# A change to a kernel

A Trainium2 kernel in raw Bass. Each change is traced through the code before it is run; then its result is given, and at the end why.

## The inputs

From the reference program:

~~~python
kernel_name = 'mk_recurrent_d2_jaxref_r8_ce2b8d'
~~~

The reference program's inputs, by name, type and shape:

~~~text
L0_attn_x: float32 [4, 1024, 256]
L0_attn_Wq: float32 [256, 256]
L0_attn_bq: float32 [256]
L0_attn_Bq: float32 [16, 256]
L0_attn_Aq: float32 [256, 16]
L0_attn_Wk: float32 [256, 256]
L0_attn_bk: float32 [256]
L0_attn_Bk: float32 [16, 256]
L0_attn_Ak: float32 [256, 16]
L0_attn_Wv: float32 [256, 256]
L0_attn_bv: float32 [256]
L0_attn_Bv: float32 [16, 256]
L0_attn_Av: float32 [256, 16]
L0_attn_Wo: float32 [256, 256]
L0_attn_bo: float32 [256]
L0_attn_Bo: float32 [16, 256]
L0_attn_Ao: float32 [256, 16]
L0_ffn_gate_w: float32 [32, 256]
L0_ffn_gate_bias: float32 [32]
L0_ffn_fc1_w: float32 [128, 256]
L0_ffn_fc2_w: float32 [256, 128]
L0_ffn_w1: float32 [32, 128, 128]
L0_ffn_w2: float32 [32, 128, 128]
L0_ffn_shared_up_w: float32 [512, 256]
L0_ffn_shared_down_w: float32 [256, 512]
L1_attn_Wq: float32 [2048, 256]
L1_attn_Wk: float32 [2048, 256]
L1_attn_Wv: float32 [2048, 256]
L1_attn_Wo: float32 [256, 2048]
L1_attn_bo: float32 [256]
L1_ffn_w1: float32 [704, 256]
L1_ffn_w2: float32 [704, 256]
L1_ffn_w3: float32 [256, 704]
~~~

## The kernel

This version passes the check below. Parts that the changes do not touch are left out, as marked.

~~~python
from contextlib import ExitStack
import numpy as np
import concourse.bass as bass
from concourse import mybir
F32 = mybir.dt.float32
FR = mybir.dt.float32r
BF16 = mybir.dt.bfloat16
ALU = mybir.AluOpType
ACT = mybir.ActivationFunctionType
AX = mybir.AxisListType
B, L, D = 4, 1024, 256
NTOK = B * L
CH = 512
NCH = NTOK // CH
E = 32
H0, D0 = 16, 16
H1, D1 = 32, 64
FF = 704
EPS = 1e-5
class Chain:
    def __init__(self, sem):
        self.sem, self.n, self.ops = sem, 0, []
    def __call__(self, fn, *waits, inc=True):
        self.ops.append((fn, waits, self.sem if inc else None, 1))
        self.n += inc
        return (self.sem, self.n)
    def dma(self, slot, out, in_, *waits):
        slot.n += 16
        self.ops.append((lambda e: e.dma_start(out, in_), waits, slot.sem, 16))
        return (slot.sem, slot.n)
    def wait(self, *waits):
        self.ops.append((None, waits, None, 0))
    def play(self, eng):
        met = {}
        def need(w):
            if w is None:
                return
            if isinstance(w, list):
                for x in w:
                    need(x)
                return
            sem, value = w
            if met.get(id(sem), 0) < value:
                eng.wait_ge(sem, value)
                met[id(sem)] = value
        for fn, waits, sem, by in self.ops:
            for w in waits:
                need(w)
            if fn is not None:
                ins = fn(eng)
                if sem is not None:
                    ins.then_inc(sem, by)
class Slot:
    def __init__(self, sem):
        self.sem, self.n = sem, 0
class Buf:
    def __init__(self, ap, slot=None):
        self.ap, self.slot, self.free, self.ready = ap, slot, [], []
class Ring:
    def __init__(self, bufs):
        self.bufs, self.at = bufs, 0
    def take(self):
        b = self.bufs[self.at % len(self.bufs)]
        self.at += 1
        return b
class Phase:
    def __init__(self, nc, name):
        self.nc, self.name, self.ctx = nc, name, ExitStack()
        self.count = 0
    def __enter__(self):
        self.ctx.__enter__()
        self.T, self.V, self.S, self.G, self.Q = (
            Chain(self.sem(f"q{x}")) for x in ("pe", "ve", "ac", "po", "sp"))
        return self
    def sem(self, name):
        return self.ctx.enter_context(self.nc.semaphore(f"{self.name}_{name}"))
    def slot(self):
        self.count += 1
        return Slot(self.sem(f"d{self.count}"))
    def sb(self, name, shape, dt=F32):
        return self.ctx.enter_context(self.nc.sbuf_tensor(f"{self.name}_{name}", shape, dt))
    def ring(self, name, n, shape, dt=F32, dma=False):
        return Ring([Buf(self.sb(f"{name}{i}", shape, dt), self.slot() if dma else None) for i in range(n)])
    def play(self):
        with self.nc.Block() as block:
            for on, chain in ((block.sync, self.Q), (block.gpsimd, self.G), (block.scalar, self.S),
                              (block.tensor, self.T), (block.vector, self.V)):
                on(chain.play)
    def __exit__(self, *a):
        return self.ctx.__exit__(*a)
def mm(out, lhsT, rhs, start, stop):
    return lambda e: e.matmul(out, lhsT, rhs, start=start, stop=stop)
def act(out, in_, func, **kw):
    return lambda e: e.activation(out, in_, func, **kw)
def tt(out, a, b, op):
    return lambda e: e.tensor_tensor(out, a, b, op)
def ts(out, a, s1, s2, op0, op1=None):
    if op1 is None:
        return lambda e: e.tensor_scalar(out, a, s1, s2, op0)
    return lambda e: e.tensor_scalar(out, a, s1, s2, op0, op1)
def stt(out, a, s, b, op0, op1):
    return lambda e: e.scalar_tensor_tensor(out=out, in0=a, scalar=s, in1=b, op0=op0, op1=op1)
def copy(out, in_):
    return lambda e: e.tensor_copy(out, in_)
def spread(ap, axis, n):
    x = ap.unsqueeze(axis)
    shape = list(x.shape)
    shape[axis] = n
    return x.broadcast_to(shape)
def tr(out, in_, ident):
    return lambda e: e.transpose(out, in_, ident)
def mm3(T, out, lh, ll, rh, rl, first, last, *waits):
    T(mm(out, lh, rh, first, False), *waits, inc=False)
    T(mm(out, lh, rl, False, False), inc=False)
    return T(mm(out, ll, rh, False, last), inc=last)
def split(P, n, h, l, src, *waits):
    a = P.V(copy(h, src), *waits)
    return P.V(tt(l, src, h.bitcast(F32), ALU.subtract), a)
def setup(nc, A, M):
    with Phase(nc, "s") as P:
        T, V, S, Q = P.T, P.V, P.S, P.Q
# ... lines 122 to 172 left out
def norm(P, M, xt, n, out, st, *waits):
    V, G = P.V, P.G
# ... lines 175 to 180 left out
        ms.append(V(lambda e, i=i: e.bn_aggr(mv[:, i, :], stats[:, i, :]), ms[i]))
    a = V(ts(var[:, 0:n], mv[:, 0:n, 1], EPS, None, ALU.add), ms)
    a = G(tt(rstd[:, 0:n], var[:, 0:n], M["half"][:, 0:n], ALU.pow), a)
    done = []
    for i in range(n):
        done.append(V(ts(out[:, i, :], xt[:, i, :], mv[:, i, 0:1], rstd[:, i:i + 1], ALU.subtract, ALU.mult), a))
    st.free = done
    return done
def first_half(nc, A, M, X):
    with Phase(nc, "f") as P:
        T, V, S, G, Q = P.T, P.V, P.S, P.G, P.Q
        ps = M["ps"]
        ident = M["ident"]
# ... lines 194 to 227 left out
        front = {}
        def load(c):
            b = xts.take()
            b.ready = [Q.dma(b.slot, b.ap[:, :, :], x_t[c], b.free)]
            return b
        loaded = {0: load(0)}
        def do_front(c):
# ... lines 235 to 244 left out
            for k in range(2):
                pb = misc.take()
                for i in range(4):
                    m = T(tr(pb.ap[:, i * 128:(i + 1) * 128], xn.ap[:, i, k * 128:(k + 1) * 128], ident[:, :]),
                          ms, pb.free)
                used.append(m)
                a = S(act(xh.ap[:, k, :], pb.ap, ACT.Copy), m, xh.free)
                v = V(tt(xl.ap[:, k, :], pb.ap, xh.ap[:, k, :].bitcast(F32), ALU.subtract), a, xl.free)
                pb.free = [v]
                xr += [a, v]
# ... lines 255 to 259 left out
            sT = scT.take()
            a = S(act(sT.ap[:, :], pb.ap[0:E, :], ACT.Sigmoid), m, sT.free)
            pb.free = [a]
            pb = misc.take()
            for i in range(4):
                m = T(tr(pb.ap[:, i * E:(i + 1) * E], sT.ap[:, i * 128:(i + 1) * 128], ident[0:E, 0:E]), a, pb.free)
            sT.free = [m]
            sc = scs.take()
            v = V(copy(sc.ap[:, :, :], pb.ap[:, 0:4 * E].rearrange("p (i e) -> p i e", e=E)), m, sc.free)
            pb.free = [v]
            pb = misc.take()
# ... lines 271 to 273 left out
            lh, ll = xlh.take(), xll.take()
            a = S(act(lh.ap[:, :], pb.ap, ACT.Copy), m, lh.free)
            v2 = V(tt(ll.ap[:, :], pb.ap, lh.ap[:, :].bitcast(F32), ALU.subtract), a, ll.free)
            pb.free = [v2]
            lat = [a, v2]
            for n in range(2):
                for h in range(2):
# ... lines 281 to 285 left out
                    qf, r1, r2, aa = qfs.take(), r1s.take(), r2s.take(), aas.take()
                    a = S(act(qf.ap[:, :], pb.ap, ACT.Identity, bias=M["bqk"][:, n, h:h + 1]), m, qf.free)
                    pb.free = [a]
                    v1 = V(copy(aa.ap[:, 0, :], qf.ap[:, :]), a, aa.free)
                    g1 = G(tt(r1.ap[:, :], qf.ap[:, :], aa.ap[:, 0, :], ALU.subtract), v1, r1.free)
                    qf.free = [g1]
                    v3 = V(copy(aa.ap[:, 1, :], r1.ap[:, :]), g1)
                    g2 = G(tt(aa.ap[:, 2, :], r1.ap[:, :], aa.ap[:, 1, :], ALU.subtract), v3)
                    r1.free = [g2]
                    dst = X["qk"][n, :, h * 128:(h + 1) * 128, c * CH:(c + 1) * CH].rearrange("s p t -> p s t")
                    q = Q.dma(aa.slot, dst, aa.ap[:, :, :], v1, v3, g2)
                    aa.free = [q]
                    stores.append(q)
            for j in range(2):
# ... lines 300 to 312 left out
                pb.free = vm
                dst = X["v"][c * CH + j * 256:c * CH + (j + 1) * 256, :].rearrange("(i p) f -> p i f", p=128)
                q = Q.dma(va.slot, dst, va.ap[:, :, :, :].rearrange("p i h d -> p i (h d)"), vm, va.ready)
                va.free = [q]
                stores.append(q)
            cw = cws.take()
            g = gt
            m = V(tt(g["sb_"][:, :, :], sc.ap[:, :, :], spread(M["gbb"][:, :], 1, 4), ALU.add),
                  v, gate_free)
            tops = [V(lambda e, i=i, j=j: e.max(g["m8"][:, 4 * i + j, :], g["sb_"][:, i, 8 * j:8 * j + 8]),
                      m, gate_free) for i in range(4) for j in range(4)]
            m8 = g["m8"][:, :, :].rearrange("p (i j) s -> p i j s", j=4)
            a = V(tt(g["gs"][:, :, :], m8[:, :, :, 0], m8[:, :, :, 1], ALU.add), tops, gate_free)
            pairs = [(0, 1), (0, 2), (0, 3), (1, 2), (1, 3), (2, 3)]
            cs = [V(tt(g["cc"][:, :, n], g["gs"][:, :, i], g["gs"][:, :, j], ALU.is_ge), a, gate_free)
                  for n, (i, j) in enumerate(pairs)]
            C = lambda n: g["cc"][:, :, n]
            W = lambda n: g["wn"][:, :, n]
            a = V(tt(W(0), C(0), C(1), ALU.add), cs)
            wins = [V(tt(W(0), W(0), C(2), ALU.add), a)]
            a = V(tt(W(1), C(3), C(4), ALU.add))
            a = V(tt(W(1), W(1), C(0), ALU.subtract), a)
            wins.append(V(ts(W(1), W(1), 1.0, None, ALU.add), a))
            a = V(tt(W(2), C(5), C(1), ALU.subtract))
            a = V(tt(W(2), W(2), C(3), ALU.subtract), a)
            wins.append(V(ts(W(2), W(2), 2.0, None, ALU.add), a))
            a = V(tt(W(3), C(2), C(4), ALU.add))
# ... lines 340 to 343 left out
            gr = lambda k: g[k][:, :, :].rearrange("p i (j s) -> p i j s", s=8)
            a = V(tt(gr("mk"), gr("sb_"), spread(g["sel"][:, :, :], 3, 8), ALU.mult), a)
            a = V(tt(gr("mk2"), gr("mk"), spread(g["nb"][:, :, :], 3, 8), ALU.add), a, b_)
            ts8 = [V(lambda e, i=i: e.max(g["t8"][:, i, :], g["mk2"][:, i, :]), a) for i in range(4)]
            rps = [V(lambda e, i=i: e.match_replace(out=g["rp"][:, i, :], in_to_replace=g["t8"][:, i, :],
                                                    in_values=g["mk2"][:, i, :], imm_value=-3e38), ts8[i])
# ... lines 350 to 352 left out
            sc.free = [a]
            b_ = V(lambda e: e.tensor_reduce(g["sm"][:, :], g["ww"][:, :, :], AX.X, ALU.add), a)
            b_ = V(lambda e: e.reciprocal(g["rc"][:, :], g["sm"][:, :]), b_)
            a = V(stt(cw.ap[:, :, :], g["ww"][:, :, :], 2.5, spread(g["rc"][:, :], 2, E),
# ... lines 357 to 359 left out
        def do_body(c):
            xh, xl, xr, lh, ll, lat, cw, cwm = front.pop(c)
            hs = hss.take()
            hm = []
            for n in range(4):
# ... lines 365 to 369 left out
                rl = rls.take()
                a = S(act(rl.ap[:, :], pb.ap, ACT.Relu), m, rl.free)
                pb.free = [a]
                a = S(act(hs.ap[:, n, :], rl.ap[:, :], ACT.Square), a, hs.free)
                rl.free = [a]
                hm.append(a)
# ... lines 376 to 378 left out
            def up(e):
                pb = hb.take()
                m = mm3(T, pb.ap, M["w1_h"][:, e, :], M["w1_l"][:, e, :], lh.ap[:, :], ll.ap[:, :], True, True,
                        pb.free, lat)
                rl, sq = rls.take(), sqs.take()
                a = S(act(rl.ap[:, :], pb.ap, ACT.Relu), m, rl.free)
                pb.free = [a]
                a = S(act(sq.ap[:, :], rl.ap[:, :], ACT.Square), a, sq.free)
                rl.free = [a]
                sq.ready = [a]
                return sq, m
            def down(e, sq):
                pb = yb.take()
                for i in range(4):
                    m = T(mm(pb.ap[:, i * 128:(i + 1) * 128], sq.ap[:, i * 128:(i + 1) * 128], M["w2"][:, e, :],
                             True, True), sq.ready, pb.free)
                sq.free = [m]
                for i in range(4):
                    src = pb.ap[:, i * 128:(i + 1) * 128]
                    if e == 0:
                        ym[i] = V(ts(y.ap[:, i, :], src, cw.ap[:, i, e:e + 1], None, ALU.mult), m, cwm, y.free)
                    else:
                        ym[i] = V(stt(y.ap[:, i, :], src, cw.ap[:, i, e:e + 1], y.ap[:, i, :], ALU.mult, ALU.add),
                                  m, ym[i])
                pb.free = list(ym)
            nxt, m_up = up(0)
            for e in range(E):
                sq = nxt
                if e + 1 < E:
                    nxt, m_up = up(e + 1)
                down(e, sq)
            lh.free = ll.free = [m_up]
            cw.free = list(ym)
            pb = misc.take()
            for i in range(4):
                m = T(tr(pb.ap[:, i * 128:(i + 1) * 128], y.ap[:, i, :], ident[:, :]), ym, pb.free)
            y.free = [m]
            yT = yTs.take()
            a = S(act(yT.ap[:, :], pb.ap, ACT.Copy), m, yT.free)
            pb.free = [a]
            for j in range(2):
                pb = misc.take()
                for i in range(2):
                    t = slice((2 * j + i) * 128, (2 * j + i + 1) * 128)
                    o = pb.ap[:, i * 256:(i + 1) * 256]
                    for n in range(4):
                        T(mm(o, hs.ap[:, n, t], M["sdn"][:, n, :], n == 0, False), hm, pb.free, inc=False)
                    m = T(mm(o, yT.ap[:, t], M["fc2"][:, :], False, True), a)
                sg = sgs.take()
                p2 = pb.ap.rearrange("p (i d) -> p i d", d=256)
                s_ = S(act(sg.ap[:, :, :], p2, ACT.Sigmoid), m, sg.free)
                v = V(tt(M["g"][:, 4 * c + 2 * j:4 * c + 2 * j + 2, :], p2, sg.ap[:, :, :], ALU.mult), s_)
                sg.free = [v]
                pb.free = [v]
            hs.free = yT.free = [m]
        do_front(0)
        for c in range(NCH):
            if c + 1 < NCH:
                do_front(c + 1)
            do_body(c)
        Q.wait(*stores)
        P.play()
def first_attention(nc, A, M, X):
    QP = (0, 0, 1, 1, 0, 2)
    KP = (0, 1, 0, 1, 2, 0)
    KS, KX = 96, 99
    with Phase(nc, "a") as P:
        T, V, S, G, Q = P.T, P.V, P.S, P.G, P.Q
        ps, ident = M["ps"], M["ident"]
        sb_ = Ring([Buf(ps[:, i, :]) for i in (0, 1)])
        st_ = Ring([Buf(ps[:, i, :]) for i in (2, 3, 4, 5)])
        pv_ = Ring([Buf(ps[:, 6, :])])
        mi_ = Ring([Buf(ps[:, 7, :])])
        q6s = P.ring("q6", 3, [KX, 4, L], BF16, dma=True)
        k6s = P.ring("k6", 3, [KX, 4, L], BF16, dma=True)
        for b in q6s.bufs:
            b.slot2 = P.slot()
        vs = P.ring("v", 2, [128, 8, H0, 32], dma=True)
        pts = P.ring("pt", 8, [128, CH])
        mxs = P.ring("mx", 2, [128, 32, 2])
        nms = P.ring("nm", 2, [128, 32])
        n3s = P.ring("n3", 2, [32, 3, 128], BF16)
        nrs = P.ring("nr", 2, [32, 2, 128])
        oTs = P.ring("oT", 2, [128, 4, L])
        rcs = P.ring("rc", 2, [128, 16])
        avs = P.ring("av", 2, [128, 256])
        aTs = P.ring("aT", 2, [128, 2, 128])
        s1s = P.ring("s1", 2, [128, 256])
        s2s = P.ring("s2", 2, [128, 256])
        xbs = P.ring("xb", 3, [128, 256], dma=True)
        ones = [V(lambda e, b=b: e.memset(b.ap[KS:KX, :, :], 1.0)) for b in k6s.bufs]
        units = [(b, g) for b in range(B) for g in range(4)]
        vbuf = {}
        def load(u):
            b, g = units[u]
            q6, k6 = q6s.take(), k6s.take()
            for n, (buf, parts) in enumerate(((q6, QP), (k6, KP))):
                for r, s in enumerate(parts):
                    src = X["qk"][n, s, g * 64:(g + 1) * 64, b * L:(b + 1) * L].rearrange("(h d) t -> d h t", d=16)
                    buf.ready = [Q.dma(buf.slot, buf.ap[r * 16:(r + 1) * 16, :, :], src, buf.free)]
            if g == 0:
                v = vs.take()
                v.ready = [Q.dma(v.slot, v.ap[:, :, :, :].rearrange("p i h d -> p i (h d)"),
                                 X["v"][b * L:(b + 1) * L, :].rearrange("(i p) f -> p i f", p=128), v.free)]
                vbuf[b] = v
            return q6, k6
        def maxima(q6, k6):
            mx, nm = mxs.take(), nms.take()
            got = []
            def piece(j, t, h):
                pb = sb_.take()
                m = T(mm(pb.ap, q6.ap[0:KS, j, t * 128:(t + 1) * 128], k6.ap[0:KS, j, h * CH:(h + 1) * CH],
                         True, True), q6.ready, k6.ready, pb.free)
                v = V(lambda e: e.tensor_reduce(mx.ap[:, j * 8 + t, h:h + 1], pb.ap, AX.X, ALU.max, negate=True),
                      m, mx.free)
                pb.free = [v]
                got.append(v)
                q6.s_read = [m]
            def rows():
                v = V(tt(nm.ap[:, :], mx.ap[:, :, 0], mx.ap[:, :, 1], ALU.min), got, nm.free)
                mx.free = [v]
                pb = mi_.take()
                m = T(tr(pb.ap[0:32, 0:128], nm.ap[:, :], ident[:, :]), v, pb.free)
                nm.free = [m]
                n3, nr = n3s.take(), nrs.take()
                p = pb.ap[0:32, 0:128]
                a = V(copy(n3.ap[:, 0, :], p), m, n3.free)
                b = V(tt(nr.ap[:, 0, :], p, n3.ap[:, 0, :], ALU.subtract), a, nr.free)
                pb.free = [b]
                a2 = V(copy(n3.ap[:, 1, :], nr.ap[:, 0, :]), b)
                a3 = V(tt(n3.ap[:, 2, :], nr.ap[:, 0, :], n3.ap[:, 1, :], ALU.subtract), a2)
                nr.free = [a3]
                for s in range(3):
                    dst = q6.ap[KS + s:KS + s + 1, :, :].rearrange("a j (t q) -> a (j t) q", q=128)
                    d = Q.dma(q6.slot2, dst, n3.ap[:, s, :], a, a2, a3, q6.free)
                n3.free = [d]
                q6.rows = [d]
            return [lambda j=j, t=t, h=h: piece(j, t, h) for j in range(4) for t in range(8) for h in range(2)], rows
        def finish(b, oT, ready):
            out = []
            def load_x(t):
                xb = xbs.take()
                xb.ready = [Q.dma(xb.slot, xb.ap[:, :], A["x"][b * L + t * 128:b * L + (t + 1) * 128, :], xb.free)]
                return xb
            hold = {}
            def one(t):
                hold[t] = [load_x(t)]
                pb = mi_.take()
                for g in range(4):
                    m = T(tr(pb.ap[:, g * 128:(g + 1) * 128], oT.ap[:, g, t * 128:(t + 1) * 128], ident[:, :]),
                          ready, pb.free)
                oT.free = [m]
                rc, av = rcs.take(), avs.take()
                p = pb.ap.rearrange("p (h r) -> p h r", r=32)
                v = V(lambda e: e.reciprocal(rc.ap[:, :], p[:, :, 16]), m, rc.free)
                v = V(tt(av.ap[:, :].rearrange("p (h d) -> p h d", d=16), p[:, :, 0:16],
                         spread(rc.ap[:, :], 2, 16), ALU.mult), v, av.free)
                pb.free = rc.free = [v]
                hold[t] += [av, v]
            def two(t):
                xb, av, v = hold[t]
                pb = mi_.take()
                for k in range(2):
                    m = T(tr(pb.ap[:, k * 128:(k + 1) * 128], av.ap[:, k * 128:(k + 1) * 128], ident[:, :]),
                          v, pb.free)
                av.free = [m]
                aT = aTs.take()
                a = S(act(aT.ap[:, :, :], pb.ap[:, 0:256].rearrange("p (k t) -> p k t", k=2), ACT.Copy), m, aT.free)
                pb.free = [a]
                hold[t] = [xb, aT, a]
            def three(t):
                xb, aT, a = hold.pop(t)
                pb = mi_.take()
                for k in range(2):
                    m = T(mm(pb.ap[:, 0:256], aT.ap[:, k, :], M["wo"][:, k, :], k == 0, k == 1), a, pb.free)
                aT.free = [m]
                s1, s2 = s1s.take(), s2s.take()
                gx = M["g"][:, b * 8 + t, :]
                v = V(tt(s1.ap[:, :], pb.ap[:, 0:256], M["bob"][:, :], ALU.add), m, s1.free)
                pb.free = [v]
                v = V(tt(s2.ap[:, :], s1.ap[:, :], gx, ALU.mult), v, s2.free)
                s1.free = [v]
                v = V(tt(gx, s2.ap[:, :], xb.ap[:, :], ALU.add), v, xb.ready)
                s2.free = xb.free = [v]
            for t in range(8):
                out += [lambda t=t: one(t), lambda t=t: two(t), lambda t=t: three(t)]
            return out
        def tasks(u, q6, k6, oT, ahead, side):
            b, g = units[u]
            v = vbuf[b]
            n_a = len(ahead)
            steps = [(h, c) for h in range(2) for c in range(8)]
            held = {}
            done = []
            def scores(i, j):
                h, c = steps[i]
                pb = st_.take()
                m = T(mm(pb.ap, k6.ap[:, j, c * 128:(c + 1) * 128], q6.ap[:, j, h * CH:(h + 1) * CH], True, True),
                      q6.rows, k6.ready, ones, pb.free)
                pt = pts.take()
                a = S(act(pt.ap[:, :], pb.ap, ACT.Exp), m, pt.free)
                pb.free = [a]
                pt.ready = [a]
                held[i, j] = pt
                return m
            for j in range(4):
                scores(0, j)
            for i in range(16):
                h, c = steps[i]
                for j in range(4):
                    if i + 1 < 16:
                        last = scores(i + 1, j)
                    for _ in range(n_a * (4 * i + j + 1) // 64 - n_a * (4 * i + j) // 64):
                        ahead.pop(0)()
                if c == 0:
                    po = pv_.take()
                for j in range(4):
                    pt = held.pop((i, j))
                    m = T(mm(po.ap[32 * j:32 * j + 32, :], v.ap[:, c, 4 * g + j, :], pt.ap[:, :], c == 0, c == 7),
                          pt.ready, v.ready, po.free)
                    pt.free = [m]
                if c == 7:
                    a = S(act(oT.ap[:, g, h * CH:(h + 1) * CH], po.ap, ACT.Copy), m, oT.free)
                    po.free = [a]
                    done.append(a)
                if side:
                    side.pop(0)()
            q6.free = k6.free = [last]
            v.free = [m]
            return done
        cur = load(0)
        nxt = load(1)
        pieces, rows = maxima(*cur)
        for p in pieces:
            p()
        rows()
        side = []
        oT, ready = oTs.take(), []
        for u, (b, g) in enumerate(units):
            if u + 2 < len(units):
                after = load(u + 2)
            pieces, rows = maxima(*nxt) if u + 1 < len(units) else ([], None)
            ready += tasks(u, *cur, oT, pieces, side)
            if rows:
                rows()
            if g == 3:
                while side:
                    side.pop(0)()
                side = finish(b, oT, ready)
                oT, ready = oTs.take(), []
            if u + 1 < len(units):
                cur, nxt = nxt, after
        while side:
            side.pop(0)()
        P.play()
def gate_network(nc, A, M, X):
    with Phase(nc, "n") as P:
        T, V, S, G, Q = P.T, P.V, P.S, P.G, P.Q
        ps, ident = M["ps"], M["ident"]
        fq = [P.sb(f"fq{i}", [128, 2, 768], FR) for i in range(2)]
        f3 = P.sb("f3", [128, 6, 256])
        raw = [P.sb(f"raw{i}", [128, 2, 768]) for i in range(2)] + [P.sb("raw3", [128, 6, 256])]
        neg = [P.sb(f"neg{i}", [128, 1536]) for i in range(3)]
        one = P.sb("one", [128, 128])
        gam = P.sb("gam", [128, 3])
        thr = P.sb("thr", [128, 2, 3])
        sl = [P.slot() for _ in range(4)]
        q = [V(lambda e, i=i: e.memset(raw[i][:, :, 704:768], 0.0)) for i in range(2)]
        q.append(V(lambda e: e.memset(raw[2][:, 5, :], 0.0)))
        mo = V(lambda e: e.memset(one[:, :], 1.0))
        ld = []
        for i, n in enumerate(("f1T", "f2T")):
            ld.append(Q.dma(sl[i], raw[i][:, :, 0:704], A[n].rearrange("(c p) o -> p c o", p=128)))
        Q.dma(sl[2], raw[2][:, 0:5, :], A["f3T"][0:640, :].rearrange("(c p) o -> p c o", p=128))
        ld.append(Q.dma(sl[2], raw[2][0:64, 5, :], A["f3T"][640:704, :], q[2]))
        sums = [V(lambda e, i=i: e.tensor_reduce(gam[:, i:i + 1], raw[i][:, :, :], AX.XY, ALU.add,
                                                 apply_absolute_value=True), ld[i], q[i]) for i in range(3)]
        m = T(mm(ps[:, 0, 0:3], one[:, :], gam[:, :], True, True), sums, mo)
        a = V(ts(thr[:, 0, :], ps[:, 0, 0:3], 1.0 / (FF * D), 1e-8, ALU.mult, ALU.add), m)
        b_ = V(ts(thr[:, 1, :], thr[:, 0, :], -0.5, None, ALU.mult), a)
        a = V(ts(thr[:, 0, :], thr[:, 0, :], 0.5, None, ALU.mult), a)
        wq = []
        for i in range(3):
            w = raw[i][:, :, :].rearrange("p a b -> p (a b)")
            o = (fq[i] if i < 2 else f3)[:, :, :].rearrange("p a b -> p (a b)")
            n = V(ts(neg[i][:, :], w, thr[:, 1, i:i + 1], None, ALU.is_lt), b_)
            wq.append(V(stt(o, w, thr[:, 0, i:i + 1], neg[i][:, :], ALU.is_gt, ALU.subtract), n, a))
        misc = Ring([Buf(ps[:, i, :]) for i in (1, 2)])
        ab = Ring([Buf(ps[:, i, :]) for i in (3, 4, 5, 6)])
        fb = Ring([Buf(ps[:, i, :]) for i in (7, 0)])
        sts = Ring([Buf((P.sb(f"st{i}", [128, 4, 6]), P.sb(f"mv{i}", [128, 4, 2]), P.sb(f"va{i}", [128, 4]),
                         P.sb(f"rs{i}", [128, 4]))) for i in range(2)])
        xns = P.ring("xn", 2, [128, 4, 256])
        xTh = P.ring("xTh", 2, [128, 2, CH], FR, dma=True)
        xTl = P.ring("xTl", 2, [128, 2, CH], FR, dma=True)
        sgs = P.ring("sg", 3, [128, CH])
        hds = P.ring("hd", 2, [128, 6, CH])
        gqs = P.ring("gq", 2, [128, 2, 256], dma=True)
        x1s = [P.slot() for _ in range(4)]
# ... lines 678 to 680 left out
        def do_front(c):
# ... lines 682 to 686 left out
            for k in range(2):
                pb = misc.take()
                for i in range(4):
                    m = T(tr(pb.ap[:, i * 128:(i + 1) * 128], xn.ap[:, i, k * 128:(k + 1) * 128], ident[:, :]),
                          ms, pb.free)
                used.append(m)
                a = S(act(xh.ap[:, k, :], pb.ap, ACT.Copy), m, xh.free)
                v = V(tt(xl.ap[:, k, :], pb.ap, xh.ap[:, k, :].bitcast(F32), ALU.subtract), a, xl.free)
                pb.free = [v]
                xr += [a, v]
            xn.free = used
            for s, x in ((0, xh), (1, xl)):
                x.store = Q.dma(x.slot, X["xT"][s, :, :, c * CH:(c + 1) * CH].rearrange("k p t -> p k t"),
                                x.ap[:, :, :].bitcast(F32), xr)
                stores.append(x.store)
            front[c] = (xh, xl, xr)
        def do_body(c):
            xh, xl, xr = front.pop(c)
            hd = hds.take()
            hm = []
            for n in range(6):
                o = slice(n * 128, (n + 1) * 128)
                pa = []
                for f in range(2):
                    pb = ab.take()
                    for k in range(2):
                        T(mm(pb.ap, fq[f][:, k, o], xh.ap[:, k, :], k == 0, False), xr, wq, pb.free, inc=False)
                        m = T(mm(pb.ap, fq[f][:, k, o], xl.ap[:, k, :], False, k == 1), inc=k == 1)
                    pa.append((pb, m))
                sg = sgs.take()
                a = S(act(sg.ap[:, :], pa[0][0].ap, ACT.Sigmoid), pa[0][1], sg.free)
                pa[0][0].free = [a]
                v = V(tt(hd.ap[:, n, :], pa[1][0].ap, sg.ap[:, :], ALU.mult), a, pa[1][1], hd.free)
# ... lines 720 to 723 left out
        def do_tail(c, hd, hm):
            for j in range(2):
                pb = fb.take()
                for i in range(2):
                    t = slice((2 * j + i) * 128, (2 * j + i + 1) * 128)
                    for n in range(6):
                        m = T(mm(pb.ap[:, i * 256:(i + 1) * 256], hd.ap[:, n, t], f3[:, n, :], n == 0, n == 5),
                              hm, pb.free)
                sg, gq = sgs.take(), gqs.take()
                a = S(act(sg.ap[:, :], pb.ap, ACT.Sigmoid), m, sg.free)
                v = V(tt(gq.ap[:, :, :].rearrange("p i d -> p (i d)"), pb.ap, sg.ap[:, :], ALU.mult), a, gq.free)
                pb.free = sg.free = [v]
                r = c * CH + j * 256
                gq.free = [Q.dma(gq.slot, X["g2"][r:r + 256, :].rearrange("(i p) d -> p i d", p=128),
                                 gq.ap[:, :, :], v)]
# ... lines 739 to 752 left out
def second_attention(nc, A, M, X, out):
    NP = H1 // 2
    NQ = L // 128
    with Phase(nc, "b") as P:
        T, V, S, G, Q = P.T, P.V, P.S, P.G, P.Q
        ps, ident = M["ps"], M["ident"]
        bank = [Buf(ps[:, i, :]) for i in range(8)]
        s_ = Ring(bank[0:3])
        pj = Ring(bank[3:5])
        t_ = Ring(bank[5:7])
        o_ = Ring(bank[7:8])
        cos, sin = P.sb("cos", [128, L]), P.sb("sin", [128, L])
        bob = P.sb("bob", [128, 256])
        maskf = P.sb("maskf", [128, 128])
        mask = P.sb("mask", [128, 128], BF16)
        identb = P.sb("identb", [128, 128], BF16)
        xThl = Ring([Buf((P.sb(f"xh{i}", [128, 2, L], FR), P.sb(f"xl{i}", [128, 2, L], FR)), P.slot())
                     for i in range(2)])
        raws = P.ring("raw", 2, [128, 2, 256], dma=True)
# ... lines 772 to 781 left out
        pps = P.ring("pp", 5, [128, 2, 256])
        pts = P.ring("pt", 5, [128, 4, 128])
        gps = P.ring("gp", 4, [128, L])
        oT = P.sb("oT", [128, NP // 2, L])
        oT_free = [[[], []] for _ in range(NP // 2)]
        wos = P.ring("wo", 1, [128, NP // 2, 256], dma=True)
        sac = P.sb("sac", [128, NQ, 256])
        nms = P.ring("nm", 8, [128, 2])
        sms = P.ring("sm", 8, [128, 2])
        rcs = P.ring("rc", 8, [128, 2])
# ... lines 792 to 799 left out
        mc = Q.dma(c0, bob[:, :], A["bo1"].partition_broadcast(128))
        mk = [V(copy(mask[:, :], maskf[:, :]), mc), V(copy(identb[:, :], ident[:, :]))]
        for b in kds.bufs:
            b.ready = [V(lambda e, b=b: e.memset(b.ap[0:64, 1, :], 0.0)),
                       V(lambda e, b=b: e.memset(b.ap[64:128, 0, :], 0.0))]
        for b in pps.bufs:
            b.ready = [G(lambda e, b=b: e.memset(b.ap[:, :, 0:64], 0.0))]
        stores = []
        w_qk = {n: A[f"W1{n}T"].rearrange("(c p) o -> p c o", p=128) for n in "qkv"}
        wo_t = A["W1oT"].rearrange("(n p) o -> p n o", p=128)
        def load_x(b):
            x = xThl.take()
            for s in range(2):
                x.ready = [Q.dma(x.slot, x.ap[s][:, :, :].bitcast(F32),
                                 X["xT"][s, :, :, b * L:(b + 1) * L].rearrange("k p t -> p k t"), x.free)]
            return x
        def load_w(p, with_v):
# ... lines 817 to 821 left out
            a = G(ts(h.ap[:, :, :], r.ap[:, :, :], 1.0, 1.0, ALU.mult, ALU.mult), a, h.free)
            a2 = G(tt(l.ap[:, :, :], r.ap[:, :, :], h.ap[:, :, :].bitcast(F32), ALU.subtract), a, l.free)
            r.free = [a2]
            h.ready = l.ready = [a, a2]
            vw = None
            if with_v:
# ... lines 828 to 830 left out
                a = G(ts(vh.ap[:, :, :], r.ap[:, :, :], 1.0, 1.0, ALU.mult, ALU.mult), m, vh.free)
                a2 = G(tt(vl.ap[:, :, :], r.ap[:, :, :], vh.ap[:, :, :].bitcast(F32), ALU.subtract), a, vl.free)
                r.free = [a2]
                vh.ready = [a, a2]
                vw = (vh, vl)
            return h, l, vw
        def project(x, w, p, res):
            h, l, vw = w
            xh, xl = x.ap
            out = []
            def qk(n, f, half):
                pb = pj.take()
                o = slice(n * 128, (n + 1) * 128)
                t = slice(half * CH, (half + 1) * CH)
                for k in range(2):
                    m = mm3(T, pb.ap, h.ap[:, k, o], l.ap[:, k, o], xh[:, k, t], xl[:, k, t], k == 0, k == 1,
                            x.ready, h.ready, pb.free)
                a = S(act(f.ap[:, t], pb.ap, ACT.Copy), m, f.free)
                pb.free = [a]
                f.got.append(a)
                h.free = l.free = x.used = [m]
            def turn(f):
                rt = rts.take()
                for i in range(4):
                    j = i ^ 1
                    rt.ready = [Q.dma(rt.slot, rt.ap[32 * i:32 * i + 32, :], f.ap[32 * j:32 * j + 32, :],
                                      f.got, rt.free)]
                f.rt = rt
            def rope(n, f):
                rt = f.rt
                g = G(tt(rt.ap[:, :], rt.ap[:, :], sin[:, :], ALU.mult), rt.ready)
                v = V(tt(f.ap[:, :], f.ap[:, :], cos[:, :], ALU.mult), rt.ready, mc)
                f.add = [g, v]
# ... lines 864 to 909 left out
        def local_unit(b, p, i, res):
# ... lines 911 to 930 left out
            def second():
                rc, sm, pp = rcs.take(), u.sm, u.pp
                v = V(lambda e: e.reciprocal(rc.ap[:, :], sm.ap[:, :]), u.es, rc.free)
                sm.free = [v]
                u.norm = [G(ts(pp.ap[:, h, 256 - n:256], pp.ap[:, h, 256 - n:256], rc.ap[:, h:h + 1], 1.0,
                               ALU.mult, ALU.mult), v) for h in range(2)]
                rc.free = u.norm
# ... lines 938 to 967 left out
            return u
        def evac(p, half, po, m):
            sl = p % (NP // 2)
            a = S(act(oT[:, sl, half * CH:(half + 1) * CH], po.ap, ACT.Copy), m, oT_free[sl][half])
            po.free = [a]
            oT_ready[sl] = oT_ready.get(sl, []) + [a]
# ... lines 974 to 999 left out
            def second():
                rc, sm, pp = rcs.take(), u.sm, u.pp
                v = V(lambda e: e.reciprocal(rc.ap[:, 0:1], sm.ap[:, 0:1]), u.es, rc.free)
                sm.free = [v]
                u.norm = [G(ts(pp.ap[:, 0:n], pp.ap[:, 0:n], rc.ap[:, 0:1], 1.0, ALU.mult, ALU.mult), v)]
                rc.free = u.norm
# ... lines 1006 to 1037 left out
        global_unit.turn = 0
        oT_ready = {}
        def outputs(b, half):
            wo = wos.take()
            wo.ready = [Q.dma(wo.slot, wo.ap[:, :, :], wo_t[:, half * 8:half * 8 + 8, :], wo.free)]
# ... lines 1043 to 1045 left out
            last = []
            def piece(t):
                if half:
                    gx = gxs.take()
                    r = slice(b * L + t * 128, b * L + (t + 1) * 128)
                    Q.dma(gx.slot, gx.ap[:, 0, :], X["g2"][r, :], gx.free)
                    gm = Q.dma(gx.slot, gx.ap[:, 1, :], X["x1"][r, :], gx.free)
                pb = pj.take()
                for n in range(8):
                    m = T(mm(pb.ap[:, 0:256], oT[:, n, t * 128:(t + 1) * 128], wo.ap[:, n, :], n == 0, n == 7),
                          ready, wo.ready, pb.free)
                for n in range(8):
                    oT_free[n][t // 4] = [m]
                wo.free = [m]
                if not half:
                    v = V(tt(sac[:, t, :], pb.ap[:, 0:256], bob[:, :], ALU.add), m, mc, sac_free.get(t))
                    pb.free = [v]
                    sac_ready[t] = v
                    return
                s1, s2, fo = s1s.take(), s2s.take(), fos.take()
                v = V(tt(s1.ap[:, :], pb.ap[:, 0:256], sac[:, t, :], ALU.add), m, sac_ready[t], s1.free)
                pb.free = [v]
                sac_free[t] = v
                v = V(tt(s2.ap[:, :], s1.ap[:, :], gx.ap[:, 0, :], ALU.mult), v, gm, s2.free)
                s1.free = [v]
                v = V(tt(fo.ap[:, :], s2.ap[:, :], gx.ap[:, 1, :], ALU.add), v, fo.free)
                s2.free = gx.free = [v]
                fo.free = [Q.dma(fo.slot, out_d[r, :], fo.ap[:, :], v)]
                stores.append(fo.free[0])
# ... lines 1075 to 1082 left out
        for piece in project(x, w, 0, res):
# ... lines 1084 to 1087 left out
        side = []
        def step(unit, more):
            if unit is not None:
                unit.stages[0]()
            pipe.insert(0, unit)
            for f in more:
                f()
            for at, stage in ((1, 1), (3, 2), (4, 3)):
                if len(pipe) > at and pipe[at] is not None:
                    pipe[at].stages[stage]()
            del pipe[5:]
# ... lines 1099 to 1139 left out
def build(nc, A, out):
    X = {
        "qk": nc.dram_tensor("qk_parts", [2, 3, 256, NTOK], BF16).ap(),
        "v": nc.dram_tensor("v_rows", [NTOK, H0 * 32], F32).ap(),
        "xT": nc.dram_tensor("xT_parts", [2, 2, 128, NTOK], F32).ap(),
        "x1": nc.dram_tensor("x1_rows", [NTOK, D], F32).ap(),
        "g2": nc.dram_tensor("g2_rows", [NTOK, D], F32).ap(),
    }
    with ExitStack() as ctx:
        def sb(name, shape, dt=F32):
            return ctx.enter_context(nc.sbuf_tensor(name, shape, dt))
        M = {
            "ps": ctx.enter_context(nc.psum_tensor("ps", [128, 8, 512], F32)),
            "ident": sb("ident", [128, 128]),
            "half": sb("half", [128, 8]),
        }
        with ExitStack() as c0:
            M["g"] = c0.enter_context(nc.sbuf_tensor("g", [128, 32, 256], F32))
            M["wo"] = c0.enter_context(nc.sbuf_tensor("wo", [128, 2, 256], F32))
            M["bob"] = c0.enter_context(nc.sbuf_tensor("bob", [128, 256], F32))
            with ExitStack() as c1:
                def sb1(name, shape, dt=F32):
                    return c1.enter_context(nc.sbuf_tensor(name, shape, dt))
# ... lines 1163 to 1183 left out
def dump(nc, M, out):
    with Phase(nc, "z") as P:
        sl = P.slot()
        P.Q.wait(P.Q.dma(sl, out.rearrange("(n p) d -> p n d", p=128), M["g"][:, :, :]))
        P.play()
STOP = 0
def layout(inputs):
    def t(a):
        return np.ascontiguousarray(np.asarray(a).T)
# ... lines 1193 to 1224 left out
def kernel(**inputs):
    from concourse import bacc
    from concourse.bass_utils import run_bass_kernel_spmd
    nc = bacc.Bacc("TRN2", target_bir_lowering=False, num_devices=1)
    arrays, A = {}, {}
    for name, a in layout(inputs).items():
        arrays[f"in_{name}"] = a
        A[name] = nc.dram_tensor(f"in_{name}", a.shape, mybir.dt.from_np(a.dtype), kind="ExternalInput").ap()
    out = nc.dram_tensor("out_0", (NTOK, D), F32, kind="ExternalOutput").ap()
    build(nc, A, out)
    r = run_bass_kernel_spmd(nc, [arrays], core_ids=[0])
    return r.results[0]["out_0"].reshape(B, L, D)
~~~

## The check

Each version is built for the chip and then run in the instruction-level simulator with its race detector on. The run must end, and the outputs must be finite and agree with the reference within bounds. A version can fail by a data race, a semaphore race, a deadlock, NaN or inf, wrong values, a read of memory that it has not written, or a refusal by the build. The simulator fills memory that was never written with NaN and refuses most reads of bytes that still belong to an earlier tile.

## Change 1, to the kernel above

~~~diff
--- before.py
+++ after.py
@@ -445,20 +445,23 @@
     with Phase(nc, "a") as P:
         T, V, S, G, Q = P.T, P.V, P.S, P.G, P.Q
         ps, ident = M["ps"], M["ident"]
-        sb_ = Ring([Buf(ps[:, i, :]) for i in (0, 1)])
-        st_ = Ring([Buf(ps[:, i, :]) for i in (2, 3, 4, 5)])
-        pv_ = Ring([Buf(ps[:, 6, :])])
-        mi_ = Ring([Buf(ps[:, 7, :])])
-        q6s = P.ring("q6", 3, [KX, 4, L], BF16, dma=True)
+        sb_ = Ring([Buf(ps[:, i, :]) for i in (0, 1, 2)])
+        st_ = Ring([Buf(ps[:, i, :]) for i in (3, 4, 5)])
+        pv_ = [Buf(ps[:, i, :]) for i in (6, 7)]
+        turn = [1]
+        def spare():
+            return pv_[1 - turn[0]]
+        q6s = P.ring("q6", 3, [KX, 2, 4, CH], BF16, dma=True)
         k6s = P.ring("k6", 3, [KX, 4, L], BF16, dma=True)
         for b in q6s.bufs:
-            b.slot2 = P.slot()
+            b.slot2 = [P.slot(), P.slot()]
+            b.rows = [None, None]
         vs = P.ring("v", 2, [128, 8, H0, 32], dma=True)
         pts = P.ring("pt", 8, [128, CH])
-        mxs = P.ring("mx", 2, [128, 32, 2])
-        nms = P.ring("nm", 2, [128, 32])
-        n3s = P.ring("n3", 2, [32, 3, 128], BF16)
-        nrs = P.ring("nr", 2, [32, 2, 128])
+        mxs = P.ring("mx", 3, [128, 16, 2])
+        nms = P.ring("nm", 3, [128, 16])
+        n3s = P.ring("n3", 2, [16, 3, 128], BF16)
+        nrs = P.ring("nr", 2, [16, 128])
         oTs = P.ring("oT", 2, [128, 4, L])
         rcs = P.ring("rc", 2, [128, 16])
         avs = P.ring("av", 2, [128, 256])
@@ -475,46 +478,52 @@
             for n, (buf, parts) in enumerate(((q6, QP), (k6, KP))):
                 for r, s in enumerate(parts):
                     src = X["qk"][n, s, g * 64:(g + 1) * 64, b * L:(b + 1) * L].rearrange("(h d) t -> d h t", d=16)
-                    buf.ready = [Q.dma(buf.slot, buf.ap[r * 16:(r + 1) * 16, :, :], src, buf.free)]
+                    if n:
+                        buf.ready = [Q.dma(buf.slot, buf.ap[r * 16:(r + 1) * 16, :, :], src, buf.free)]
+                    else:
+                        for h in range(2):
+                            buf.ready = [Q.dma(buf.slot, buf.ap[r * 16:(r + 1) * 16, h, :, :],
+                                               src[:, :, h * CH:(h + 1) * CH], buf.free)]
             if g == 0:
                 v = vs.take()
                 v.ready = [Q.dma(v.slot, v.ap[:, :, :, :].rearrange("p i h d -> p i (h d)"),
                                  X["v"][b * L:(b + 1) * L, :].rearrange("(i p) f -> p i f", p=128), v.free)]
                 vbuf[b] = v
             return q6, k6
-        def maxima(q6, k6):
+        def maxima(q6, k6, half):
             mx, nm = mxs.take(), nms.take()
             got = []
             def piece(j, t, h):
                 pb = sb_.take()
-                m = T(mm(pb.ap, q6.ap[0:KS, j, t * 128:(t + 1) * 128], k6.ap[0:KS, j, h * CH:(h + 1) * CH],
+                m = T(mm(pb.ap, q6.ap[0:KS, half, j, t * 128:(t + 1) * 128], k6.ap[0:KS, j, h * CH:(h + 1) * CH],
                          True, True), q6.ready, k6.ready, pb.free)
-                v = V(lambda e: e.tensor_reduce(mx.ap[:, j * 8 + t, h:h + 1], pb.ap, AX.X, ALU.max, negate=True),
+                v = V(lambda e: e.tensor_reduce(mx.ap[:, j * 4 + t, h:h + 1], pb.ap, AX.X, ALU.max, negate=True),
                       m, mx.free)
                 pb.free = [v]
                 got.append(v)
-                q6.s_read = [m]
+            def both():
+                v = V(tt(nm.ap[:, :], mx.ap[:, :, 0], mx.ap[:, :, 1], ALU.min), got, nm.free)
+                mx.free = nm.ready = [v]
             def rows():
-                v = V(tt(nm.ap[:, :], mx.ap[:, :, 0], mx.ap[:, :, 1], ALU.min), got, nm.free)
-                mx.free = [v]
-                pb = mi_.take()
-                m = T(tr(pb.ap[0:32, 0:128], nm.ap[:, :], ident[:, :]), v, pb.free)
+                pb = spare()
+                p = pb.ap[0:16, 0:128]
+                m = T(tr(p, nm.ap[:, :], ident[:, :]), nm.ready, pb.free)
                 nm.free = [m]
                 n3, nr = n3s.take(), nrs.take()
-                p = pb.ap[0:32, 0:128]
                 a = V(copy(n3.ap[:, 0, :], p), m, n3.free)
-                b = V(tt(nr.ap[:, 0, :], p, n3.ap[:, 0, :], ALU.subtract), a, nr.free)
+                b = V(tt(nr.ap[:, :], p, n3.ap[:, 0, :], ALU.subtract), a, nr.free)
                 pb.free = [b]
-                a2 = V(copy(n3.ap[:, 1, :], nr.ap[:, 0, :]), b)
-                a3 = V(tt(n3.ap[:, 2, :], nr.ap[:, 0, :], n3.ap[:, 1, :], ALU.subtract), a2)
+                a2 = V(copy(n3.ap[:, 1, :], nr.ap[:, :]), b)
+                a3 = V(tt(n3.ap[:, 2, :], nr.ap[:, :], n3.ap[:, 1, :], ALU.subtract), a2)
                 nr.free = [a3]
                 for s in range(3):
-                    dst = q6.ap[KS + s:KS + s + 1, :, :].rearrange("a j (t q) -> a (j t) q", q=128)
-                    d = Q.dma(q6.slot2, dst, n3.ap[:, s, :], a, a2, a3, q6.free)
+                    dst = q6.ap[KS + s:KS + s + 1, half, :, :].rearrange("a j (t q) -> a (j t) q", q=128)
+                    d = Q.dma(q6.slot2[half], dst, n3.ap[:, s, :], a, a2, a3, q6.free)
                 n3.free = [d]
-                q6.rows = [d]
-            return [lambda j=j, t=t, h=h: piece(j, t, h) for j in range(4) for t in range(8) for h in range(2)], rows
-        def finish(b, oT, ready):
+                q6.rows[half] = d
+            return [lambda j=j, t=t, h=h: piece(j, t, h) for j in range(4) for t in range(4)
+                    for h in range(2)], both, rows
+        def finish(b, half, oT, ready, place):
             out = []
             def load_x(t):
                 xb = xbs.take()
@@ -523,7 +532,7 @@
             hold = {}
             def one(t):
                 hold[t] = [load_x(t)]
-                pb = mi_.take()
+                pb = place()
                 for g in range(4):
                     m = T(tr(pb.ap[:, g * 128:(g + 1) * 128], oT.ap[:, g, t * 128:(t + 1) * 128], ident[:, :]),
                           ready, pb.free)
@@ -537,7 +546,7 @@
                 hold[t] += [av, v]
             def two(t):
                 xb, av, v = hold[t]
-                pb = mi_.take()
+                pb = place()
                 for k in range(2):
                     m = T(tr(pb.ap[:, k * 128:(k + 1) * 128], av.ap[:, k * 128:(k + 1) * 128], ident[:, :]),
                           v, pb.free)
@@ -548,7 +557,7 @@
                 hold[t] = [xb, aT, a]
             def three(t):
                 xb, aT, a = hold.pop(t)
-                pb = mi_.take()
+                pb = place()
                 for k in range(2):
                     m = T(mm(pb.ap[:, 0:256], aT.ap[:, k, :], M["wo"][:, k, :], k == 0, k == 1), a, pb.free)
                 aT.free = [m]
@@ -560,74 +569,83 @@
                 s1.free = [v]
                 v = V(tt(gx, s2.ap[:, :], xb.ap[:, :], ALU.add), v, xb.ready)
                 s2.free = xb.free = [v]
-            for t in range(8):
-                out += [lambda t=t: one(t), lambda t=t: two(t), lambda t=t: three(t)]
+            ts_ = range(4 * half, 4 * half + 4)
+            for i in range(6):
+                for lag, f in ((2, three), (1, two), (0, one)):
+                    if 0 <= i - lag < 4:
+                        out.append(lambda f=f, t=ts_[i - lag]: f(t))
             return out
-        def tasks(u, q6, k6, oT, ahead, side):
+        bufs = [load(0), load(1)]
+        steps = [(u, h, c) for u in range(len(units)) for h in range(2) for c in range(8)]
+        held, late = {}, []
+        emitted = [0, []]
+        def ahead(slot):
+            while late and late[0][0] <= slot:
+                late.pop(0)[1]()
+            n = min(slot + 52, 40 + slot * 9 // 8, 64 * len(units))
+            while emitted[0] < n:
+                k = emitted[0]
+                if k % 32 == 0:
+                    emitted[1] = maxima(*bufs[k // 64], k // 32 % 2)
+                emitted[1][0][k % 32]()
+                emitted[0] += 1
+                if k % 32 == 31:
+                    emitted[1][1]()
+                    late.append((slot + (4 if slot else 0), emitted[1][2]))
+        def scores(i, j):
+            u, h, c = steps[i]
+            q6, k6 = bufs[u]
+            pb = st_.take()
+            m = T(mm(pb.ap, k6.ap[:, j, c * 128:(c + 1) * 128], q6.ap[:, h, j, :], True, True),
+                  q6.rows[h], k6.ready, ones, pb.free)
+            pt = pts.take()
+            a = S(act(pt.ap[:, :], pb.ap, ACT.Exp), m, pt.free)
+            pb.free = [a]
+            pt.ready = [a]
+            held[i, j] = pt
+            if (h, c, j) == (1, 7, 3):
+                q6.free = k6.free = [m]
+        ahead(0)
+        while late:
+            late.pop(0)[1]()
+        for j in range(4):
+            scores(0, j)
+        side = []
+        oT, done = oTs.take(), [[], []]
+        for i, (u, h, c) in enumerate(steps):
             b, g = units[u]
             v = vbuf[b]
-            n_a = len(ahead)
-            steps = [(h, c) for h in range(2) for c in range(8)]
-            held = {}
-            done = []
-            def scores(i, j):
-                h, c = steps[i]
-                pb = st_.take()
-                m = T(mm(pb.ap, k6.ap[:, j, c * 128:(c + 1) * 128], q6.ap[:, j, h * CH:(h + 1) * CH], True, True),
-                      q6.rows, k6.ready, ones, pb.free)
-                pt = pts.take()
-                a = S(act(pt.ap[:, :], pb.ap, ACT.Exp), m, pt.free)
-                pb.free = [a]
-                pt.ready = [a]
-                held[i, j] = pt
-                return m
+            if (h, c) == (0, 1) and u + 2 < len(units):
+                bufs.append(load(u + 2))
             for j in range(4):
-                scores(0, j)
-            for i in range(16):
-                h, c = steps[i]
-                for j in range(4):
-                    if i + 1 < 16:
-                        last = scores(i + 1, j)
-                    for _ in range(n_a * (4 * i + j + 1) // 64 - n_a * (4 * i + j) // 64):
-                        ahead.pop(0)()
-                if c == 0:
-                    po = pv_.take()
-                for j in range(4):
-                    pt = held.pop((i, j))
-                    m = T(mm(po.ap[32 * j:32 * j + 32, :], v.ap[:, c, 4 * g + j, :], pt.ap[:, :], c == 0, c == 7),
-                          pt.ready, v.ready, po.free)
-                    pt.free = [m]
-                if c == 7:
-                    a = S(act(oT.ap[:, g, h * CH:(h + 1) * CH], po.ap, ACT.Copy), m, oT.free)
-                    po.free = [a]
-                    done.append(a)
-                if side:
-                    side.pop(0)()
-            q6.free = k6.free = [last]
+                ahead(4 * i + j + 1)
+                if i + 1 < len(steps):
+                    scores(i + 1, j)
+            if c == 0:
+                turn[0] ^= 1
+                po = pv_[turn[0]]
+            for j in range(4):
+                pt = held.pop((i, j))
+                m = T(mm(po.ap[32 * j:32 * j + 32, :], v.ap[:, c, 4 * g + j, :], pt.ap[:, :], c == 0, c == 7),
+                      pt.ready, v.ready, po.free)
+                pt.free = [m]
             v.free = [m]
-            return done
-        cur = load(0)
-        nxt = load(1)
-        pieces, rows = maxima(*cur)
-        for p in pieces:
-            p()
-        rows()
-        side = []
-        oT, ready = oTs.take(), []
-        for u, (b, g) in enumerate(units):
-            if u + 2 < len(units):
-                after = load(u + 2)
-            pieces, rows = maxima(*nxt) if u + 1 < len(units) else ([], None)
-            ready += tasks(u, *cur, oT, pieces, side)
-            if rows:
-                rows()
-            if g == 3:
-                while side:
-                    side.pop(0)()
-                side = finish(b, oT, ready)
-                oT, ready = oTs.take(), []
-            if u + 1 < len(units):
-                cur, nxt = nxt, after
+            if c == 7:
+                a = S(act(oT.ap[:, g, h * CH:(h + 1) * CH], po.ap, ACT.Copy), m, oT.free)
+                po.free = [a]
+                done[h].append(a)
+                if g == 3:
+                    if i + 1 < len(steps):
+                        place = spare
+                    else:
+                        while side:
+                            side.pop(0)()
+                        place = Ring(sb_.bufs + st_.bufs + pv_).take
+                    side += finish(b, h, oT, done[h], place)
+                    if h == 1:
+                        oT, done = oTs.take(), [[], []]
+            elif 2 <= c <= 5 and side:
+                side.pop(0)()
         while side:
             side.pop(0)()
         P.play()
~~~

### Trace

1. Hunks in order.
 - Banks: `sb_` takes 0-2, `st_` takes 3-5, and `pv_` is a plain list of 6 and 7 with `turn` and `spare()`; `mi_` is gone.
 - Buffers: q6 becomes [99,2,4,512], with two `slot2` semaphores and two `rows` entries per buffer. mx, nm, n3 and nr shrink to 16 rows; mx and nm become rings of 3.
 - `load` issues 12 DMAs per q6.
 - `maxima` works per half and is divided into pieces, `both` and `rows`.
 - `finish` works per half, takes `place`, and is skewed.
 - `tasks` becomes one flat loop over 256 steps, with `ahead(slot)` and `late`.

2. Shapes. q6 holds 2*4*512 = 4096 elements per partition, as 4*1024 did. Its DMA destination `[16, h, :, :]` is [16,4,512], and `src[:, :, h*CH:(h+1)*CH]` is [16,4,512]. A piece uses lhsT [96,128] and rhs [96,512]. Scores use [99,128] and [99,512], and the output is one 2 KiB bank. `tr(p, nm.ap...)` turns [128,16] into [16,128]. The row index is `j * 4 + t`. The destination has j stride 512 and t stride 128, so `(j t)` merges into 16 rows in the same order. mx goes from 512 to 384 bytes, nm from 256 to 192, and nr and n3 do not grow, so space closes. Three more semaphores are needed in this phase, which is small against the 256 on the core, of which some are reserved.

3. Can `scores` read `q6.rows[h]` while it is None or stale from the unit three earlier? `need(None)` skips the wait, so emission order decides. `ahead(0)` has n = min(52,40) = 40: pieces 0-31, `both`, then 32-39. The `while late` loop emits rows for half 0 before `scores(0, j)`. Half-unit m needs rows before `scores(8m, 0)`, emitted just after `ahead(32m-3)`.
 - m=1: 64 pieces need slot*9//8 >= 24, so slot 22, with rows at 26; the limit is 29.
 - m=2: slot 50, rows 54, limit 61.
 - m=3: slot 79, rows 83, limit 93.
 - m=4: slot+52 >= 160 gives 108, rows 112, limit 125.
 - Later: slot 32m-20, rows 32m-16, limit 32m-3. For m=31 this is 972, 976 and 989.
 The append at `slot + (4 if slot else 0)` and the pop at the head of `ahead` close this.

4. Does `bufs[k // 64]` exist, and is its old content finished with? Unit 2 starts at k=128: 9*slot//8 >= 89 gives slot 80, while `load(2)` runs at step 1, before slot 5. Unit U later starts near slot 64U-51 and is loaded before slot 64U-123. The load at (u,0,1) reuses the buffer of unit u-1. Its last scores were emitted at step 16u-2 and set `q6.free = k6.free = [m]`. All pieces of u-1 precede that matmul on TensorE, where the Trainium skill states that matmuls complete in program order. For u=0 the load takes the third, unused buffer.

5. DMA semaphores. Each q6 load adds 12*16 = 192, and `ready` keeps the last total, so no partial count is waited on. `slot2[half]` gains 48 per unit, and `rows[half]` is the third DMA's total. The Trainium skill warns that a shared count may be filled by a later DMA. Here the next three on that slot come a ring turn later, behind `q6.free` and a new V result, and the waited total counts every DMA issued so far. `n3.free = [d]` likewise covers all three reads. With separate slots, half 1's rows cannot fill half 0's wait.

6. Rows of half 1 are written while half 0 is being scored. They touch partitions 96-98 of `half` = 1 only; scores with h=0 read `ap[:, 0, j, :]`. The free columns are disjoint. The ones rows belong to k6, are set once, and k6 loads write partitions 0-95.

7. Banks 6 and 7. Initially turn=1, so `spare()` is bank 6 for the first rows, leaving `pb.free = [b]`. Step 0 flips to turn 0 and po is bank 6; its matmuls carry `po.free`, hence wait b. Spare is then bank 7. At c=7 the evacuation sets `po.free = [a]`. At the next c=0, `ahead` runs before the flip and still uses the idle bank; after the flip that bank becomes po with its newest free. The old po becomes spare, guarded by a. Before the last step, side tasks run only at c 2-5, after the flip. Could transposes in the spare bank disturb an open accumulation? They are in another 2 KiB bank, and po restarts each quadrant with `c == 0`. That closes the written-bits question.

8. mx and nm. Half-unit m's `both` sets `mx.free = nm.ready = [v]`, and rows sets `nm.free` 4 slots later. The same nm returns at m+3, around 96 slots later. `got` has 32 entries when `both` passes it and is not extended later.

9. pts has 8 buffers: step i holds four and `scores(i+1)` takes four, last freed by PV of i-1, already emitted. `st_` with three banks waits on exp's `pb.free`. v: each step sets `v.free`; the load for the next batch reuses the buffer of batch b-1, whose last PV is emitted.

10. `finish` has 12 tasks per half, popped four per half-unit. Half 0 appears at (g=3,h=0,c=7); four run in h=1, leaving 8; 12 more make 20, which take five half-units and end in unit g=2, h=0 of the next batch. That batch writes the other oT, and this oT returns two batches later with `oT.free` set by t=7. Half 0 tasks read columns 0-511 while half 1 evacuates 512-1023. `done[h]` has four entries at the call and `done` is rebound at h=1, so the stored wait list does not change.

11. The skew: order is three(i-2), two(i-1), one(i). xb ring 3 is reused after three(i-3); av ring 2 after two(i-2); aT ring 2 for t takes the buffer of t-2, whose three(t-2) comes earlier in an iteration. Writers therefore find the right `free`. The final `Ring(...)` joins lists of Buf whose `free` values are current, after the eight leftover tasks are drained through spare.

12. Deadlock: every stored wait names a value already emitted, and each chain plays in emission order, so no cycle can form. The removed `mi_` waits are replaced by `pb.free` on the spare Buf.

13. No fault was found. The riskiest access is scores reading the row maxima in q6, closed by `q6.rows[h]` with rows emitted at least 3 slots early. The next is sharing banks 6 and 7, closed by `po.free` and `pb.free`. The forecast is that the version passes.

Verdict before the run: it passes the check (chance of passing: 93 in 100).

### Result

The version passed the check.

## Why change 1 passed

A near version read memory that it had not written, or went out of bounds:

~~~text
RuntimeError: Attempt to read data for sbuf tensor a_q60 (id: 92) accessed memory that's potentially conflicting with
  - wqkv_h (line 1180, 
~~~

From that version to this one:

~~~diff
--- before.py
+++ after.py
@@ -583,5 +583,5 @@
             while late and late[0][0] <= slot:
                 late.pop(0)[1]()
-            n = min(slot + 50, 34 + slot * 9 // 8, 64 * len(units))
+            n = min(slot + 52, 40 + slot * 9 // 8, 64 * len(units))
             while emitted[0] < n:
                 k = emitted[0]
~~~

The weakest place is the ordering of the row maxima before `scores`, and it rests on emission order alone. `scores` waits on `q6.rows[h]`. While that entry is None, `need` returns and no wait is issued.

Rows of half-unit m, for m of 1 or more, must be emitted by `ahead(32m-3)`. They are queued when piece 32(m+1) is out, and run 4 slots later. With `40 + slot * 9 // 8`, 64 pieces are out at slot 22, so the rows come at 26 and the limit is 29.

The near version has `34 + slot * 9 // 8`, which needs `slot * 9 // 8` to be at least 30. That gives slot 27, with rows at 31. `scores(8, 0)` and `scores(8, 1)` are emitted after `ahead(29)` and `ahead(30)`, while `rows[1]` of unit 0 is still None. They read partitions 96 to 98 of half 1 with no wait on the row DMAs.

The message names `a_q60`, which is that first buffer. Its bytes still count as `wqkv_h`, an earlier tensor allocated at line 1180. Which instruction read them is not printed, so those two matmuls are the likely ones. The other changed term, `slot + 50`, is harmless: where it sets the pace, from m=5 on, it still gives rows at 32m-14. The deciding rule comes from the code (`if w is None: return`), and the message, a read of `a_q60` bytes not yet written, agrees with it.

On a chip. No chip run of this version is shown, and a pass in the simulator leaves that open.

The trace in hindsight. The forecast was right. Step 3 decided it: it asked whether `rows[h]` could be None and computed slot 22, rows at 26, limit 29. Those values recount, as do 50/54/61, 79/83/93, 108/112/125 and 972/976/989. Slot 80 in step 4, the 192 and 48 in step 5 and the 20 tasks in step 10 also recount. Step 3 credits the append and the pop; the constant 40 supplies the margin of 3 slots that step 13 names. The pass settles, for the simulator, the sharing of banks 6 and 7 and the skewed rings.

To carry over. When a wait is looked up at emission time and may be None, compute the emission slot of its producer and of its first consumer during the ramp as well as in the steady state; here a start constant of 34 instead of 40 removed the wait.
